# Moving the FFN transpose to another PSUM bank and reordering the per-trip schedule on the tensor, scalar and vector engines

A Trainium2 kernel in raw Bass, reviewed for correctness before it was run.

## The reference

~~~python
import numpy as np
import jax
import jax.numpy as jnp
def _softmax(x, axis=-1):
    return jax.nn.softmax(x, axis=axis)
def _gelu(x):
    return jax.nn.gelu(x, approximate=True)
def _silu(x):
    return jax.nn.silu(x)
def _sigmoid(x):
    return jax.nn.sigmoid(x)
def _layernorm(x, axis=-1, eps=1e-05):
    m = jnp.mean(x, axis=axis, keepdims=True)
    v = jnp.var(x, axis=axis, keepdims=True)
    return (x - m) / jnp.sqrt(v + eps)
def _scatter_add(tgt, idx, src, axis=0):
    return tgt.at[idx].add(src)
def _segment_sum(src, seg, n):
    return jax.ops.segment_sum(src, seg, n)
kernel_name = 'mk_flamingo_gated_d1_seqx_r4_aa0103'
def setup_inputs(seed: int=0):
    np.random.seed(seed)
    _w = jnp.asarray
    def _rec_inputs():
        import jax
        import jax.numpy as jnp
        _rk = jax.random.key(seed)
        x = 0.0003765 + 1 * jax.random.normal(jax.random.fold_in(_rk, 1), (128, 128, 256), jnp.float32)
        _lenS = 128 - jax.random.randint(jax.random.fold_in(_rk, 7), (128,), 0, max(1, 128 // 4) + 1, jnp.int32)
        _lenS2 = 128 - jax.random.randint(jax.random.fold_in(_rk, 8), (128,), 0, max(1, 128 // 4) + 1, jnp.int32)
        _ctx_1024P = jax.random.normal(jax.random.fold_in(_rk, 11), (128, 16, 256), jnp.float32)
        _ctx_1024c = jax.random.dirichlet(jax.random.fold_in(_rk, 511), 0.3 * jnp.ones((16,), jnp.float32), (128, 128))
        _ctx_1024t = jnp.einsum('bsk,bkd->bsd', _ctx_1024c, _ctx_1024P)
        _ctx_1024t = _ctx_1024t * jax.lax.rsqrt(jnp.mean(jnp.square(_ctx_1024t)) + 1e-12) * 0.953939
        ctx_1024 = -0.000292821 + 1.00034 * (_ctx_1024t + 0.3 * jax.random.normal(jax.random.fold_in(_rk, 611), (128, 128, 256), jnp.float32))
        _validS = jnp.arange(128)[None, :] < _lenS[:, None]
        _validS2 = jnp.arange(128)[None, :] < _lenS2[:, None]
        _causal = jnp.tril(jnp.ones((128, 128), dtype=bool))
        mask_1x1xSxS2_ik0 = jnp.where(jnp.broadcast_to(_validS2[0:1, None, None, :], (1, 1, 128, 128)), 0, 1).astype(jnp.int32)
        _g = jax.random.normal(jax.random.fold_in(_rk, 9001), (2, 1), jnp.float32)
        _g = jnp.sign(_g) * jnp.maximum(jnp.abs(_g), 1.0) + (_g == 0) * 1.0
        g_xattn = _g[0]
        g_ffn = _g[1]
        return (x, ctx_1024, mask_1x1xSxS2_ik0, g_xattn, g_ffn)
    x, ctx_1024, mask_1x1xSxS2_ik0, g_xattn, g_ffn = _rec_inputs()
    def _L0_xattn_setup():
        import jax, jax.numpy as jnp
        import numpy as np
        HEADS = 16
        key = jax.random.key(seed)
        ks = jax.random.split(key, 8)
        N, S, E = (2, 512, 256)
        scale = 1.0 / np.sqrt(E)
        inp = {'values': jax.random.normal(ks[0], (N, S, E), jnp.float32), 'keys': jax.random.normal(ks[1], (N, S, E), jnp.float32), 'query': jax.random.normal(ks[2], (N, S, E), jnp.float32), 'mask': jnp.tril(jnp.ones((1, 1, S, S), jnp.int32)), 'Wv': jax.random.normal(ks[3], (E, E), jnp.float32) * scale, 'bv': jnp.zeros((E,), jnp.float32), 'Wk': jax.random.normal(ks[4], (E, E), jnp.float32) * scale, 'bk': jnp.zeros((E,), jnp.float32), 'Wq': jax.random.normal(ks[5], (E, E), jnp.float32) * scale, 'bq': jnp.zeros((E,), jnp.float32), 'Wo': jax.random.normal(ks[6], (E, E), jnp.float32) * scale, 'bo': jnp.zeros((E,), jnp.float32)}
        return inp
    _L0_xattn_all = _L0_xattn_setup()
    _L0_xattn_in = {k: v for k, v in _L0_xattn_all.items() if k in ('Wv', 'bv', 'Wk', 'bk', 'Wq', 'bq', 'Wo', 'bo')}
    del _L0_xattn_all
    def _L0_ffn_setup():
        import jax, jax.numpy as jnp
        import numpy as np
        D_MODEL = 256
        key = jax.random.key(seed)
        k_x, k_w, k_a1, k_a2 = jax.random.split(key, 4)
        x = jax.random.normal(k_x, (4, 512, D_MODEL), dtype=jnp.float32)
        weight = jax.random.normal(k_w, (D_MODEL, D_MODEL), dtype=jnp.float32) * 0.02
        aux_weight1 = jax.random.normal(k_a1, (D_MODEL, D_MODEL), dtype=jnp.float32) * 0.02
        aux_weight2 = jax.random.normal(k_a2, (D_MODEL, D_MODEL), dtype=jnp.float32) * 0.02
        bias = jnp.zeros((D_MODEL,), dtype=jnp.float32)
        return {'x': x, 'weight': weight, 'aux_weight1': aux_weight1, 'aux_weight2': aux_weight2, 'bias': bias}
    _L0_ffn_all = _L0_ffn_setup()
    _L0_ffn_in = {k: v for k, v in _L0_ffn_all.items() if k in ('weight', 'aux_weight1', 'aux_weight2', 'bias')}
    del _L0_ffn_all
    return {'x': x, 'ctx_1024': ctx_1024, 'mask_1x1xSxS2_ik0': mask_1x1xSxS2_ik0, 'g_xattn': g_xattn, 'g_ffn': g_ffn, 'L0_xattn_Wv': _L0_xattn_in['Wv'], 'L0_xattn_bv': _L0_xattn_in['bv'], 'L0_xattn_Wk': _L0_xattn_in['Wk'], 'L0_xattn_bk': _L0_xattn_in['bk'], 'L0_xattn_Wq': _L0_xattn_in['Wq'], 'L0_xattn_bq': _L0_xattn_in['bq'], 'L0_xattn_Wo': _L0_xattn_in['Wo'], 'L0_xattn_bo': _L0_xattn_in['bo'], 'L0_ffn_weight': _L0_ffn_in['weight'], 'L0_ffn_aux_weight1': _L0_ffn_in['aux_weight1'], 'L0_ffn_aux_weight2': _L0_ffn_in['aux_weight2'], 'L0_ffn_bias': _L0_ffn_in['bias']}
def reference(x, ctx_1024, mask_1x1xSxS2_ik0, g_xattn, g_ffn, L0_xattn_Wv, L0_xattn_bv, L0_xattn_Wk, L0_xattn_bk, L0_xattn_Wq, L0_xattn_bq, L0_xattn_Wo, L0_xattn_bo, L0_ffn_weight, L0_ffn_aux_weight1, L0_ffn_aux_weight2, L0_ffn_bias):
    import jax
    import jax.numpy as jnp
    def _L0_xattn_ref(values, keys, query, mask, Wv, bv, Wk, bk, Wq, bq, Wo, bo):
        import jax, jax.numpy as jnp
        import numpy as np
        HEADS = 16
        N, Lq, E = query.shape
        H = HEADS
        D = E // H
        v = (values @ Wv + bv).reshape(N, -1, H, D)
        k = (keys @ Wk + bk).reshape(N, -1, H, D)
        q = (query @ Wq + bq).reshape(N, Lq, H, D)
        energy = jnp.einsum('nqhd,nkhd->nhqk', q, k)
        neg = jnp.finfo(energy.dtype).min
        energy = jnp.where(mask == 0, neg, energy)
        attn = jax.nn.softmax(energy / jnp.sqrt(jnp.asarray(D, energy.dtype)), axis=-1)
        out = jnp.einsum('nhqk,nkhd->nqhd', attn, v).reshape(N, Lq, E)
        return out @ Wo + bo
    def _L0_ffn_ref(x, weight, aux_weight1, aux_weight2, bias):
        import jax, jax.numpy as jnp
        import numpy as np
        D_MODEL = 256
        h = jnp.einsum('btc,cd->btd', x, weight)
        h = jnp.einsum('btc,cd->btd', h, aux_weight1)
        h = jnp.einsum('btc,cd->btd', h, aux_weight2)
        return jnp.tanh(h + bias)
    x = x + jnp.tanh(g_xattn[0]) * _L0_xattn_ref(ctx_1024, ctx_1024, _layernorm(x, axis=-1), mask_1x1xSxS2_ik0, L0_xattn_Wv, L0_xattn_bv, L0_xattn_Wk, L0_xattn_bk, L0_xattn_Wq, L0_xattn_bq, L0_xattn_Wo, L0_xattn_bo)
    x = x + jnp.tanh(g_ffn[0]) * _L0_ffn_ref(_layernorm(x, axis=-1), L0_ffn_weight, L0_ffn_aux_weight1, L0_ffn_aux_weight2, L0_ffn_bias)
    return x
_drawn_inputs = setup_inputs
def setup_inputs(seed=0):
    import zlib
    import numpy as np
    out = dict(_drawn_inputs(seed))
    spreads = {'L0_xattn_bv': (0.0, 0.1),
     'L0_xattn_bk': (0.0, 0.1),
     'L0_xattn_bq': (0.0, 0.1),
     'L0_xattn_bo': (0.0, 0.1),
     'L0_ffn_bias': (0.0, 0.1)}
    factors = {}
    for name, (base, spread) in spreads.items():
        noise = np.random.default_rng([zlib.crc32(name.encode()), seed]).standard_normal(out[name].shape)
        drawn = base * np.exp(spread * noise) if base else spread * noise
        out[name] = jnp.asarray(drawn.astype(out[name].dtype))
    for name, factor in factors.items():
        out[name] = (out[name] * factor).astype(out[name].dtype)
    return out
~~~

## The kernel before

This version passed the check below.

Parts that the change does not touch are left out, as marked.

~~~python
from contextlib import ExitStack
import concourse.bass as bass
from concourse import mybir
F32 = mybir.dt.float32
F32R = mybir.dt.float32r
BF16 = mybir.dt.bfloat16
I32 = mybir.dt.int32
ACT = mybir.ActivationFunctionType
ALU = mybir.AluOpType
AX = mybir.AxisListType
P = 128
E = 256
KT = E // P
H = 16
D = E // H
G = 4
ROWS = 2 * D
SLOTS = H // G
PAIR = 2
TOK = PAIR * P
X_RING = 8
Y_RING = 4
V_RING = 3
EPS = 1e-5
FAR = 2.0 ** 100
def gated_xattn_block(nc, x, ctx, mask, g_xattn, g_ffn, Wv, bv, Wk, bk, Wq, bq, Wo, bo,
                      W1, W2, W3, b_ffn, out):
    NP = x.shape[0] // PAIR
    NB = NP * PAIR
    END = NP - 6
# ... lines 31 to 33 left out
    with ExitStack() as stack:
        def sb(name, shape, dt=F32):
            return stack.enter_context(nc.sbuf_tensor(name, shape, dt))
        def psum(name, shape):
            return stack.enter_context(nc.psum_tensor(name, shape, F32))
        def sem(name):
            return stack.enter_context(nc.semaphore(name))
# ... lines 41 to 46 left out
        w1_s, w2_s, w3_s = (sb(n, [P, KT, E]) for n in ("w1_s", "w2_s", "w3_s"))
        wq_s, wk_s, wv_s, wo_s, wf_s = (sb(n, [P, 2, KT, E], F32R) for n in ("wq_s", "wk_s", "wv_s", "wo_s", "wf_s"))
        bq_c, bk_c, bv_c = (sb(n, [P, KT]) for n in ("bq_c", "bk_c", "bv_c"))
        parity, one_row = sb("parity", [P, 2]), sb("one_row", [P, KT, 2])
        q_scale = sb("q_scale", [P, 2])
        q_bias, k_bias = sb("q_bias", [P, KT, 2]), sb("k_bias", [P, KT, 2])
        bv_wide = sb("bv_wide", [P, KT, P])
        bo_raw, bo_wide, bf_wide = sb("bo_raw", [1, E]), sb("bo_wide", [P, E]), sb("bf_wide", [P, E])
        ones_row = sb("ones_row", [1, P])
        c_eps, c_minus_half = sb("c_eps", [P, 2 * PAIR]), sb("c_minus_half", [P, 2 * PAIR])
        gates, tgates = sb("gates", [P, 2]), sb("tgates", [P, 2])
        x_in = [sb(f"x_in{i}", [P, PAIR, E]) for i in range(X_RING)]
        ctx_in = [sb(f"ctx_in{i}", [P, PAIR, E]) for i in range(2)]
        ctx_T = sb("ctx_T", [P, KT, TOK])
        xn, yn = sb("xn", [P, PAIR, E]), sb("yn", [P, PAIR, E])
        xT, cT, yT, aT = (sb(n, [P, 2, KT, TOK], F32R) for n in ("xT", "cT", "yT", "aT"))
        q_aug = [sb(f"q_aug{i}", [P, PAIR, SLOTS, P]) for i in range(2)]
        k_aug = [sb(f"k_aug{i}", [P, PAIR, SLOTS, P]) for i in range(2)]
        v_ones = [sb(f"v_ones{i}", [P, PAIR, H, 2 * D]) for i in range(V_RING)]
        neg_max = [sb(f"neg_max{i}", [P, D + P]) for i in range(2)]
        probs = [sb(f"probs{i}", [P, G, SLOTS, P]) for i in range(2)]
        a_den = [sb(f"a_den{i}", [P, 2, KT, PAIR, P]) for i in range(2)]
        a_rows, den_wide, a_norm = (sb(n, [P, KT * TOK]) for n in ("a_rows", "den_wide", "a_norm"))
        den, den_r = sb("den", [P, 32]), sb("den_r", [P, 32])
        y = [sb(f"y{i}", [P, PAIR, E]) for i in range(Y_RING)]
        th = sb("th", [P, PAIR, E])
        stat6 = sb("stat6", [P, 2, PAIR, 6])
        stat2 = [sb(f"stat2{i}", [P, 2, PAIR, 2]) for i in range(2)]
        ln_t = sb("ln_t", [P, 5, 2 * PAIR])
        ln_v = sb("ln_v", [P, 5, PAIR])
        wT_s, w23_s, w123_s, wo_g = y[1], y[2], y[3], yn
        scratch_a = nc.dram_tensor("scratch_a", [2, P, KT * TOK], F32, kind="Internal").ap()
        scratch_r = nc.dram_tensor("scratch_r", [2 * G, KT * TOK], F32, kind="Internal").ap()
        ps_s = psum("ps_s", [P, G, SLOTS, P])
        ps_x = psum("ps_x", [P, SLOTS, P])
        ps_m = [psum(f"ps_m{i}", [P, 512]) for i in range(3)]
        BANK = {"xT": 0, "k": 0, "q": 1, "v": 1, "yT": 0, "o": 2, "f": 2}
        def bank(name, p):
            if p == 0 and name == "xT":
                return ps_m[2]
            if p == 0 and name == "v":
                return ps_x[:].rearrange("p s q -> p (s q)")
            if p >= NP - 3 and name == "o" or p == NP - 1 and name == "yT":
                return ps_m[1]
            return ps_m[0 if p == NP - 1 and name == "f" else BANK[name]]
        x_landed = [sem(f"x_landed{i}") for i in range(X_RING)]
        ctx_landed = [sem(f"ctx_landed{i}") for i in range(2)]
        y_stored = [sem(f"y_stored{i}") for i in range(Y_RING)]
        wk_landed, wq_landed, wv_landed, qk_bias_landed, mask_landed, gates_landed = (sem(n) for n in (
            "wk_landed", "wq_landed", "wv_landed", "qk_bias_landed", "mask_landed", "gates_landed"))
        ffn_landed, out_landed, bf_landed = sem("ffn_landed"), sem("out_landed"), sem("bf_landed")
        sa_landed, a_landed, den_landed, r_landed, wide_landed = (sem(n) for n in (
            "sa_landed", "a_landed", "den_landed", "r_landed", "wide_landed"))
        consts_ready, zeros_ready, ones_ready, spreads_ready, scales_ready, biases_ready = (sem(n) for n in (
            "consts_ready", "zeros_ready", "ones_ready", "spreads_ready", "scales_ready", "biases_ready"))
        w_high, wk_ready, wq_ready, wv_ready, far_ready, far_turned, farT_ready = (sem(n) for n in (
            "w_high", "wk_ready", "wq_ready", "wv_ready", "far_ready", "far_turned", "farT_ready"))
        product_done, product_kept, gates_ready, out_weight, bias_done, bo_ready, out_high, wo_ready, wf_ready, bv_ready = (
            sem(n) for n in ("product_done", "product_kept", "gates_ready", "out_weight", "bias_done", "bo_ready", "out_high",
                             "wo_ready", "wf_ready", "bv_ready"))
        (ctx_turned, cT_high, cT_ready, xT_done, xT_high, xT_ready, yT_done, yT_high, yT_ready, k_done, k_ready, q_done,
         q_ready, v_done, v_ready, o_done, y_ready, f_done, f_kept, f_biased, th_ready, th_gated, res_ready, stat1_ready,
         stat2_ready, recip_ready, a_norm_ready, aT_high, aT_ready, x_biased) = (sem(n) for n in (
             "ctx_turned", "cT_high", "cT_ready", "xT_done", "xT_high", "xT_ready", "yT_done", "yT_high", "yT_ready", "k_done",
             "k_ready", "q_done", "q_ready", "v_done", "v_ready", "o_done", "y_ready", "f_done", "f_kept", "f_biased", "th_ready",
             "th_gated", "res_ready", "stat1_ready", "stat2_ready", "recip_ready", "a_norm_ready", "aT_high", "aT_ready",
             "x_biased"))
        xn_ready, yn_ready = sem("xn_ready"), sem("yn_ready")
        (s_done, max_ready, max_turned, q_ready2, t_done, t_masked, probs_ready, pv_done, a_ready) = (sem(n) for n in (
            "s_done", "max_ready", "max_turned", "q_ready2", "t_done", "t_masked", "probs_ready", "pv_done", "a_ready"))
        ln_step, ln_v_step, dve_step = sem("ln_step"), sem("ln_v_step"), sem("dve_step")
        IDENT = 2
        RSTD = 8
        block = stack.enter_context(nc.Block())
        def wait(eng, semaphore, value):
            if value > 0:
                eng.wait_ge(semaphore, value)
        def is_pair(p):
            return 0 <= p < NP
        def is_batch(i):
            return 0 <= i < NB
        def yn_of(p):
            return ctx_in[0] if p == NP - 1 else yn
        def yT_of(p):
            return xT if p == NP - 1 else yT
        def th_of(p):
            return xn if p == NP - 1 else th
        def flat(a):
            return a.rearrange("p a b -> p (a b)")
        def heads_of(slot):
            return [(j, (slot // 2) * 2 * G + 2 * j + slot % 2) for j in range(G)]
        @block.sync
        def _(sp):
# ... lines 140 to 143 left out
            def load_x(p):
                wait(sp, y_ready, p - X_RING + 1)
                sp.dma_start(x_in[p % X_RING][:], x_v[:, p]).then_inc(x_landed[p % X_RING], 16)
            def load_ctx(p):
# ... lines 148 to 167 left out
            def wo_rows(src, m):
                return src.rearrange("(m j a d) n -> m a j d n", m=KT, a=2, d=D)[m]
            def load_later():
                for dst, src in ((w2_s, W2), (w3_s, W3), (w1_s, W1)):
# ... lines 172 to 210 left out
            for t in range(NP):
                if is_pair(t - 7):
                    store(t - 7)
                if t > 0 and is_pair(t + 2):
                    load_ctx(t + 2)
                if is_pair(t - 2):
# ... lines 217 to 245 left out
        def _(pool):
# ... lines 247 to 252 left out
            def rstd(run):
# ... lines 254 to 269 left out
                pool.wait_ge(ln_step, RSTD * run + 7)
                nc.gpsimd.tensor_scalar(nm, a, -1.0, None, ALU.mult).then_inc(ln_step, 1)
                pool.wait_ge(ln_step, RSTD * run + 8)
            def normalise(which, dst, src, ready):
# ... lines 274 to 281 left out
            def normalise_y(p):
                wait(pool, yT_done, p)
                pool.wait_ge(y_ready, p + 1)
                normalise(1, yn, y[p % Y_RING], yn_ready)
            def add_out_bias(p):
# ... lines 287 to 291 left out
            def low_of_ctx(p):
                pool.wait_ge(cT_high, p + 1)
                nc.gpsimd.tensor_tensor(flat(cT[:, 1]), flat(ctx_T[:]), flat(cT[:, 0]), ALU.subtract).then_inc(cT_ready, 1)
            def divide_a(p):
                pool.wait_ge(a_landed, 16 * (p + 1))
# ... lines 297 to 324 left out
            for t in range(NP):
                if t > 0 and is_pair(t + 1):
                    low_of_ctx(t + 1)
                if is_pair(t - 6):
# ... lines 329 to 338 left out
                    pool.wait_ge(stat1_ready, t + 3)
                if is_pair(t - 4):
                    pool.wait_ge(stat2_ready, t - 3)
                rstd(t + 2)
                if is_pair(t + 2):
                    normalise_x(t + 2)
                if is_pair(t - 4):
                    normalise_y(t - 4)
                if is_pair(t - 3):
                    low_of_a(t - 3)
            for p in range(NP - 4, NP - 1):
                pool.wait_ge(stat2_ready, p + 1)
                rstd(p + 6)
                normalise_y(p)
            pool.wait_ge(ln_v_step, 1)
            nc.gpsimd.tensor_tensor(ln_v[:, 1, :], ln_v[:, 0, :], c_minus_half[:, 0:PAIR], ALU.pow).then_inc(ln_v_step, 1)
        @block.tensor
        def _(pe):
            PARTS = ((0, 0), (0, 1), (1, 0))
            TERMS = [(k, a, b) for k in range(KT) for a, b in PARTS]
            def transposes(dst, src):
                for k in range(KT):
                    for b in range(PAIR):
                        last = nc.tensor.transpose(dst[:, k * TOK + b * P:k * TOK + (b + 1) * P], src[:, b, k * P:(k + 1) * P], ident[:])
                return last
            def project_T(dst, w, src):
                for m in range(KT):
                    for n, (k, a, b) in enumerate(TERMS):
                        last = nc.tensor.matmul(dst[:, m * TOK:(m + 1) * TOK], w[:, a, k, m * P:(m + 1) * P], src[:, b, k, :],
                                                start=(n == 0), stop=(n == len(TERMS) - 1))
                return last
            def project(dst, src, w):
                for i in range(PAIR):
                    for n, (k, a, b) in enumerate(TERMS):
                        last = nc.tensor.matmul(dst[:, i * E:(i + 1) * E], src[:, a, k, i * P:(i + 1) * P], w[:, b, k, :],
                                                start=(n == 0), stop=(n == len(TERMS) - 1))
                return last
            def turn_x(p):
                wait(pe, k_ready, p)
                pe.wait_ge(xn_ready, PAIR * (p + 1))
                transposes(bank("xT", p), xn).then_inc(xT_done, 1)
            def turn_y(p):
                if p + 6 < NP:
                    pe.wait_ge(xT_ready, p + 7)
                else:
                    pe.wait_ge(k_ready, NP)
                wait(pe, yT_ready, p if p < NP - 1 else 0)
                pe.wait_ge(yn_ready, PAIR * (p + 1))
                transposes(bank("yT", p), yn_of(p)).then_inc(yT_done, 1)
            def make_k(p):
                if p == 0:
                    pe.wait_ge(wk_ready, 1)
                if p > 0:
                    pe.wait_ge(xT_ready, p + 1)
                wait(pe, yT_ready, p - 5)
                pe.wait_ge(cT_ready, p + 1)
                project_T(bank("k", p), wk_s, cT).then_inc(k_done, 1)
            def make_q(p):
                if p == 0:
                    pe.wait_ge(wq_ready, 1)
                if p == 1:
                    pe.wait_ge(q_ready, 1)
                if p > 1:
                    pe.wait_ge(v_ready, p)
                pe.wait_ge(cT_ready, p + 1)
                pe.wait_ge(xT_ready, p + 1)
                project_T(bank("q", p), wq_s, xT).then_inc(q_done, 1)
            def make_v(p):
                if p == 0:
                    pe.wait_ge(wv_ready, 1)
                if p > 0:
                    pe.wait_ge(q_ready, p + 1)
                project(bank("v", p), cT, wv_s).then_inc(v_done, 1)
            def make_o(p):
                if p == 0:
                    pe.wait_ge(wo_ready, 1)
                if p < END + 2:
                    wait(pe, f_kept, p - 1)
                elif p == END + 2:
                    pe.wait_ge(f_biased, p - 1)
                else:
                    pe.wait_ge(v_ready, NP)
                    pe.wait_ge(y_ready, p)
                pe.wait_ge(aT_ready, p + 1)
                project(bank("o", p), aT, wo_s).then_inc(o_done, 1)
            def make_f(p):
                if p == 0:
                    pe.wait_ge(wf_ready, 1)
                if p < NP - 4:
                    pe.wait_ge(y_ready, p + 2)
                elif p < NP - 1:
                    pe.wait_ge(f_biased, p)
                pe.wait_ge(yT_ready, p + 1)
                project(bank("f", p), yT_of(p), wf_s).then_inc(f_done, 1)
            def scores(i):
                p, n = i // 2, i % 2
                pe.wait_ge(k_ready, p + 1)
                pe.wait_ge(q_ready, p + 1)
                wait(pe, t_masked, i - 1)
                for s in range(SLOTS):
                    for j in range(G):
                        rows = slice(j * ROWS, (j + 1) * ROWS)
                        nc.tensor.matmul(ps_s[:, j, s, :], q_aug[p % 2][rows, n, s, :], k_aug[p % 2][rows, n, s, :],
                                         start=(s == 0), stop=False, tile_position=(j * ROWS, 0), skip_group_check=True)
# ... lines 443 to 449 left out
            def turn_max(i):
                pe.wait_ge(max_ready, i + 1)
                if i == 0:
                    pe.wait_ge(farT_ready, 1)
                wait(pe, a_ready, i - 2 if i < NB - 1 else i - 1)
                for a in range(2):
                    last = nc.tensor.transpose(ps_x[:, a, :], neg_max[i % 2][:, a * D:a * D + P], ident[:])
# ... lines 457 to 467 left out
            def weigh_values(i):
                p, n = i // 2, i % 2
                pe.wait_ge(v_ready, p + 1)
                pe.wait_ge(probs_ready, i + 1)
                pe.wait_ge(q_ready2, i + 3 if i < NB - 3 else min(i + 2, NB))
                wait(pe, a_ready, i)
                for s in range(SLOTS):
# ... lines 475 to 478 left out
            def turn_weight(w):
                for k in range(KT):
                    for j in range(KT):
                        last = nc.tensor.transpose(ps_m[2][:, j * E + k * P:j * E + (k + 1) * P], w[:, k, j * P:(j + 1) * P], ident[:])
                last.then_inc(product_done, 1)
            def multiply(w_T, rhs):
                for m in range(KT):
                    for k in range(KT):
                        last = nc.tensor.matmul(ps_m[2][:, m * E:(m + 1) * E], w_T[:, k, m * P:(m + 1) * P], rhs[:, k, :],
                                                start=(k == 0), stop=(k == KT - 1))
                last.then_inc(product_done, 1)
            def product(stage):
                if stage == 0:
                    pe.wait_ge(v_ready, 1)
                    pe.wait_ge(ffn_landed, 16 * 3)
                    turn_weight(w2_s)
                if stage == 1:
                    pe.wait_ge(product_kept, 1)
                    multiply(wT_s, w3_s)
                if stage == 2:
                    pe.wait_ge(product_kept, 2)
                    turn_weight(w1_s)
                if stage == 3:
                    pe.wait_ge(product_kept, 3)
                    multiply(wT_s, w23_s)
                if stage == 4:
                    pe.wait_ge(product_kept, 4)
                    pe.wait_ge(out_landed, 16 * (4 * KT + 1))
                    pe.wait_ge(bv_ready, 1)
                    pe.wait_ge(ones_ready, 1)
                    o = ps_m[2][:, 0:E]
                    nc.tensor.matmul(o, ones_row[:], bo_raw[:], start=True, stop=False)
                    for k in range(KT):
                        last = nc.tensor.matmul(o, bv_wide[:, k, :], wo_raw[:, k, :], start=False, stop=(k == KT - 1))
                    last.then_inc(bias_done, 1)
            pe.wait_ge(consts_ready, IDENT)
            make_k(0)
            turn_x(0)
            make_v(0)
            make_q(0)
            pe.wait_ge(v_ready, 1)
            pe.wait_ge(far_ready, 1)
            nc.tensor.transpose(ps_x[:, 0, :], far[:], ident[:]).then_inc(far_turned, 1)
            turn_x(1)
            for t in range(NP):
                for half in range(2):
                    i = 2 * t + half
                    if is_batch(i - 1):
                        turn_max(i - 1)
                    if is_batch(i):
                        scores(i)
                    if is_batch(i - 3):
                        weigh_values(i - 3)
                    if i == NB - 1:
                        weigh_values(i - 2)
                    if half == 0:
                        if is_pair(t - 4):
                            make_o(t - 4)
                        if is_pair(t - 5):
                            turn_y(t - 5)
                        if t < 4:
                            make_q(t + 1)
                            make_k(t + 1)
                    else:
                        if is_pair(t + 1):
                            make_v(t + 1)
                    if is_batch(i - 1):
                        scores_T(i - 1)
                    if half == 0:
                        if t >= 4 and is_pair(t + 1):
                            make_q(t + 1)
                            make_k(t + 1)
                    else:
                        if is_pair(t - 5):
                            make_f(t - 5)
                        if is_pair(t + 2):
                            turn_x(t + 2)
                    product(i)
            y4, y3, y2, y1, last = (NP - n for n in range(5, 0, -1))
            turn_max(NB - 1)
            scores_T(NB - 1)
            weigh_values(NB - 2)
            make_o(y3)
            turn_y(y4)
            weigh_values(NB - 1)
            make_o(y2)
            make_f(y4)
            turn_y(y3)
            make_o(y1)
            make_f(y3)
            turn_y(y2)
            make_f(y2)
            make_o(last)
            turn_y(y1)
            make_f(y1)
            turn_y(last)
            make_f(last)
        @block.scalar
        def _(act):
            def high(dst, src, done, count, ready):
                act.wait_ge(done, count)
                nc.scalar.activation(flat(dst[:, 0]), src, ACT.Copy).then_inc(ready, 1)
            def high_of_ctx(p):
                wait(act, k_done, p)
                wait(act, v_done, p)
                high(cT, flat(ctx_T[:]), ctx_turned, p + 1, cT_high)
            def high_of_x(p):
                wait(act, q_done, p)
                high(xT, bank("xT", p)[:], xT_done, p + 1, xT_high)
            def high_of_y(p):
                wait(act, f_done, p if p < NP - 1 else 0)
                high(yT_of(p), bank("yT", p)[:], yT_done, p + 1, yT_high)
            def high_of_a(p):
                wait(act, o_done, p)
# ... lines 593 to 599 left out
            def spread_k(p):
                act.wait_ge(k_done, p + 1)
                wait(act, t_done, 2 * (p - 1))
                spread(k_aug[p % 2], bank("k", p), parity, k_bias, k_ready)
            def spread_q(p):
                act.wait_ge(q_done, p + 1)
                wait(act, t_done, 2 * (p - 1))
                spread(q_aug[p % 2], bank("q", p), q_scale, q_bias, q_ready)
            def keep_v(p):
                if p < V_RING:
                    act.wait_ge(ones_ready, p + 2)
                act.wait_ge(v_done, p + 1)
                wait(act, pv_done, 2 * (p - V_RING + 1))
                nc.scalar.activation(v_ones[p % V_RING][:].rearrange("p n h c -> p (n h) c")[:, :, 0:D],
                                     bank("v", p)[:].rearrange("p (g d) -> p g d", d=D), ACT.Copy).then_inc(v_ready, 1)
            def exponents(i):
                act.wait_ge(t_masked, i + 1)
# ... lines 617 to 624 left out
            def keep_f(p):
                act.wait_ge(f_done, p + 1)
                wait(act, res_ready, p)
                nc.scalar.activation(flat(th[:]), bank("f", p)[:], ACT.Copy).then_inc(f_kept, 1)
            def tanh(p):
                act.wait_ge(f_biased, p + 1)
                nc.scalar.activation(flat(th_of(p)[:]), flat(th_of(p)[:]), ACT.Tanh).then_inc(th_ready, 1)
            def gate(p):
                act.wait_ge(th_ready, p + 1)
                nc.scalar.activation(flat(th[:]), flat(th[:]), ACT.Copy, scale=tgates[:, 1:2]).then_inc(th_gated, 1)
            def load_rows(dst, src, landed):
                for k in range(KT):
                    nc.scalar.dma_start(dst[:, k, :], src.rearrange("(a k r) n -> k a r n", k=KT, r=32)[k]).then_inc(landed, 16)
            def split(dst, src, landed, count):
                act.wait_ge(landed, 16 * count)
                nc.scalar.activation(flat(dst[:, 0]), flat(src[:]), ACT.Copy).then_inc(w_high, 1)
            load_rows(wk_raw, Wk, wk_landed)
            load_rows(wv_raw, Wv, wv_landed)
            high_of_ctx(0)
            split(wk_s, wk_raw, wk_landed, KT)
            split(wq_s, wq_raw, wq_landed, 1)
            split(wv_s, wv_raw, wv_landed, KT)
            high_of_x(0)
            act.wait_ge(biases_ready, 1)
            spread_k(0)
            keep_v(0)
            spread_q(0)
            high_of_ctx(1)
            high_of_x(1)
            act.wait_ge(gates_landed, 16 * 2)
            nc.scalar.activation(tgates[:], gates[:], ACT.Tanh).then_inc(gates_ready, 1)
            for t in range(NP):
                if is_batch(2 * t - 2):
                    exponents(2 * t - 2)
                if is_batch(2 * t - 3):
                    keep_a(2 * t - 3)
                if is_pair(t - 6):
                    tanh(t - 6)
                    gate(t - 6)
                if is_pair(t - 5):
                    high_of_y(t - 5)
                if is_pair(t + 1):
                    spread_q(t + 1)
                if is_batch(2 * t - 1):
                    exponents(2 * t - 1)
                if is_pair(t + 1):
                    spread_k(t + 1)
                    keep_v(t + 1)
                if is_batch(2 * t - 2):
                    keep_a(2 * t - 2)
                if t == NP - 1:
                    keep_a(2 * t - 1)
                if is_pair(t - 3):
                    high_of_a(t - 3)
                if is_pair(t + 2):
                    high_of_ctx(t + 2)
                if is_pair(t - 5) and t - 5 < END:
                    keep_f(t - 5)
                if is_pair(t + 2):
                    high_of_x(t + 2)
                if t == 2:
                    act.wait_ge(out_weight, 1)
                    for dst, src in ((wo_s, wo_g), (wf_s, w123_s)):
                        nc.scalar.activation(flat(dst[:, 0]), flat(src[:]), ACT.Copy).then_inc(out_high, 1)
            y4, y3, y2, y1, last = (NP - n for n in range(5, 0, -1))
            exponents(NB - 2)
            tanh(END)
            keep_a(NB - 2)
            exponents(NB - 1)
            high_of_a(y2)
            high_of_y(y4)
            keep_a(NB - 1)
            high_of_a(y1)
            high_of_y(y3)
            tanh(y4)
            tanh(y3)
            high_of_y(y2)
            high_of_a(last)
            tanh(y2)
            high_of_y(y1)
            tanh(y1)
            high_of_y(last)
            tanh(last)
        @block.vector
        def _(dve):
            def setup_spreads():
# ... lines 711 to 718 left out
            def setup_biases():
                dve.wait_ge(spreads_ready, 1)
                nc.vector.tensor_copy(ident_4[:], ident_sum[:])
                dve.wait_ge(qk_bias_landed, 16 * 2)
                nc.vector.tensor_scalar(q_scale[:], parity[:], float(D) ** -0.5, None, ALU.mult).then_inc(scales_ready, 1)
                wide = [P, KT, 2]
                nc.vector.tensor_tensor(k_bias[:], bk_c[:].unsqueeze(2).to_broadcast(wide), parity[:].unsqueeze(1).to_broadcast(wide),
# ... lines 726 to 741 left out
            def keep_product(stage):
                if stage < 4:
                    dst = (wT_s, w23_s, wT_s, w123_s)[stage]
                    dve.wait_ge(product_done, stage + 1)
                    nc.vector.tensor_copy(flat(dst[:]), ps_m[2][:]).then_inc(product_kept, 1)
                if stage == 0:
                    dve.wait_ge(out_landed, 16 * (4 * KT + 1))
                    nc.vector.tensor_copy(bv_wide[:], bv_c[:].unsqueeze(2).to_broadcast([P, KT, P])).then_inc(bv_ready, 1)
                if stage == 3:
                    dve.wait_ge(gates_ready, 1)
                    nc.vector.tensor_scalar(flat(wo_g[:]), flat(wo_raw[:]), tgates[:, 0:1], None, ALU.mult).then_inc(out_weight, 1)
                if stage == 4:
                    dve.wait_ge(bias_done, 1)
                    nc.vector.tensor_scalar(bo_wide[:], ps_m[2][:, 0:E], tgates[:, 0:1], None, ALU.mult).then_inc(bo_ready, 1)
            def low(dst, src, high_ready, count, ready):
                dve.wait_ge(high_ready, count)
                nc.vector.tensor_tensor(flat(dst[:, 1]), src, flat(dst[:, 0]), ALU.subtract).then_inc(ready, 1)
            def turn_ctx(p):
                dve.wait_ge(ctx_landed[p % 2], 16 * G * (p // 2 + 1))
                wait(dve, cT_ready, p)
                nc.vector.transpose(ctx_T[:].rearrange("p k (g c) -> p g k c", c=32),
                                    ctx_in[p % 2][:].rearrange("p n (b k r) -> p (n b) k r", k=KT, r=32)).then_inc(ctx_turned, 1)
            def low_of_ctx(p):
                low(cT, flat(ctx_T[:]), cT_high, p + 1, cT_ready)
            def low_of_x(p):
                low(xT, bank("xT", p)[:], xT_high, p + 1, xT_ready)
            def low_of_y(p):
                low(yT_of(p), bank("yT", p)[:], yT_high, p + 1, yT_ready)
            steps = [0]
            def moments(which, src, dst, ready):
# ... lines 772 to 778 left out
                last.then_inc(ready, 1)
            def moments_of_x(p):
                dve.wait_ge(x_landed[p % X_RING], 16 * (p // X_RING + 1))
                wait(dve, ln_step, RSTD * (p - 1))
                wait(dve, stat1_ready, p)
                moments(0, x_in[p % X_RING], stat2[p % 2], stat1_ready)
            def maxima(i):
# ... lines 786 to 788 left out
                nc.vector.tensor_reduce(out_v, ps_s[:], AX.X, ALU.max, negate=True).then_inc(max_ready, 1)
            def append_max(i):
                dve.wait_ge(max_turned, i + 1)
                q = q_aug[i // 2 % 2][:, i % 2].rearrange("p (m a) q -> p m (a q)", a=2)
# ... lines 793 to 800 left out
            def add_residual(p):
                dve.wait_ge(o_done, p + 1)
                dve.wait_ge(x_biased, p + 1)
                wait(dve, y_stored[p % Y_RING], 16 * (p // Y_RING))
                nc.vector.tensor_tensor(flat(y[p % Y_RING][:]), bank("o", p)[:], flat(x_in[p % X_RING][:]), ALU.add).then_inc(y_ready, 1)
            def moments_of_y(p):
                dve.wait_ge(y_ready, p + 1)
                dve.wait_ge(ln_step, RSTD * (p + 5))
                moments(1, y[p % Y_RING], stat2[p % 2], stat2_ready)
# ... lines 810 to 820 left out
            def bias_f(p):
# ... lines 822 to 824 left out
                if END < p < NP - 1:
                    dve.wait_ge(res_ready, p)
                nc.vector.tensor_tensor(flat(th_of(p)[:]).rearrange("p (a b) -> p a b", a=PAIR), bank("f", p)[:].rearrange("p (a b) -> p a b", a=PAIR),
                                        bf_wide[:].unsqueeze(1).to_broadcast([P, PAIR, E]), ALU.add).then_inc(f_biased, 1)
            def finish_last(p):
# ... lines 830 to 832 left out
            def normalise_last_y(p):
# ... lines 834 to 847 left out
                dve.wait_ge(ln_v_step, 7)
                nc.vector.tensor_scalar(nm, a, -1.0, None, ALU.mult).then_inc(ln_v_step, 1)
                dve.wait_ge(ln_v_step, 8)
                for i in range(PAIR):
                    nc.vector.tensor_scalar(yn_of(p)[:, i, :], y[p % Y_RING][:, i, :], r[:, i:i + 1], nm[:, i:i + 1],
                                            ALU.mult, ALU.add).then_inc(yn_ready, 1)
            for i in range(2):
                nc.vector.memset(stat2[i][:].rearrange("p a b c -> p (a b c)"), 1.0)
            setup_spreads()
            moments_of_x(0)
            turn_ctx(0)
            low_of_ctx(0)
            rest(wk_s, wk_raw, w_high, 1, wk_ready)
            setup_biases()
            rest(wq_s, wq_raw, w_high, 2, wq_ready)
            rest(wv_s, wv_raw, w_high, 3, wv_ready)
            moments_of_x(1)
            low_of_x(0)
            setup_mask()
            moments_of_x(2)
            turn_ctx(1)
            low_of_ctx(1)
            low_of_x(1)
            keep_far()
            dve.wait_ge(zeros_ready, 2)
            for t in range(NP):
                if is_batch(2 * t - 1):
                    append_max(2 * t - 1)
                if t > 0 and is_pair(t + 1):
                    low_of_x(t + 1)
                if is_batch(2 * t):
                    maxima(2 * t)
                if is_pair(t - 4):
                    add_residual(t - 4)
                if is_pair(t - 5):
                    low_of_y(t - 5)
                if is_batch(2 * t - 1):
                    mask_transposed(2 * t - 1)
                keep_product(2 * t)
                if is_pair(t + 2):
                    turn_ctx(t + 2)
                if is_batch(2 * t):
                    append_max(2 * t)
                if is_pair(t - 4):
                    moments_of_y(t - 4)
                if is_batch(2 * t + 1):
                    maxima(2 * t + 1)
                if is_pair(t - 2):
                    reciprocals(t - 2)
                if is_pair(t + 3):
                    moments_of_x(t + 3)
                if is_batch(2 * t):
                    mask_transposed(2 * t)
                keep_product(2 * t + 1)
                if t == 2:
                    rest(wo_s, wo_g, out_high, 1, wo_ready)
                    rest(wf_s, w123_s, out_high, 2, wf_ready)
            y4, y3, y2, y1, last = (NP - n for n in range(5, 0, -1))
            append_max(NB - 1)
            bias_f(END)
            mask_transposed(NB - 1)
            divide_last_a(y2)
            reciprocals(y1)
            add_residual(y3)
            moments_of_y(y3)
            low_of_last_a(y2)
            finish_last(END)
            low_of_y(y4)
            divide_last_a(y1)
            add_residual(y2)
            moments_of_y(y2)
            low_of_last_a(y1)
            bias_f(y4)
            reciprocals(last)
            low_of_y(y3)
            finish_last(y4)
            add_residual(y1)
            moments_of_y(y1)
            bias_f(y3)
            low_of_y(y2)
            divide_last_a(last)
            finish_last(y3)
            bias_f(y2)
            low_of_last_a(last)
            add_residual(last)
            moments_of_y(last)
            normalise_last_y(last)
            low_of_y(y1)
            finish_last(y2)
            bias_f(y1)
            low_of_y(last)
            finish_last(y1)
            bias_f(last)
            finish_last(last)
_INS = ["x", "ctx_1024", "mask_1x1xSxS2_ik0", "g_xattn", "g_ffn", "L0_xattn_Wv", "L0_xattn_bv", "L0_xattn_Wk",
        "L0_xattn_bk", "L0_xattn_Wq", "L0_xattn_bq", "L0_xattn_Wo", "L0_xattn_bo", "L0_ffn_weight",
        "L0_ffn_aux_weight1", "L0_ffn_aux_weight2", "L0_ffn_bias"]
def kernel(**inputs):
# ... lines 946 to 950 left out
    for name in _INS:
        a = np.ascontiguousarray(inputs[name])
        arrays[f"in_{name}"] = a
        args.append(nc.dram_tensor(f"in_{name}", a.shape, mybir.dt.from_np(a.dtype), kind="ExternalInput").ap())
    shape = np.shape(inputs["x"])
    args.append(nc.dram_tensor("out_0", shape, F32, kind="ExternalOutput").ap())
    gated_xattn_block(nc, *args)
    r = run_bass_kernel_spmd(nc, [arrays], core_ids=[0])
    return r.results[0]["out_0"]
~~~

## The change

The transposed second layer norm (`yT`) leaves bank 0, which it shared with `xT` and `k`, and joins `o` and `f` in bank 2 for every pair handled in the main loop. `make_k` therefore no longer waits on `yT_ready`. The value projection is issued as two halves around `scores_T`, so the tensor engine has work while the vector engine finishes its maxima. The scalar and vector queues are reordered to match: `high_of_y`, `low_of_y`, `keep_v` and `moments_of_x` move later, while `moments_of_y` and `append_max` move earlier.

~~~diff
--- before.py
+++ after.py
@@ -79,17 +79,19 @@
         scratch_r = nc.dram_tensor("scratch_r", [2 * G, KT * TOK], F32, kind="Internal").ap()
         ps_s = psum("ps_s", [P, G, SLOTS, P])
         ps_x = psum("ps_x", [P, SLOTS, P])
         ps_m = [psum(f"ps_m{i}", [P, 512]) for i in range(3)]
-        BANK = {"xT": 0, "k": 0, "q": 1, "v": 1, "yT": 0, "o": 2, "f": 2}
+        BANK = {"xT": 0, "k": 0, "q": 1, "v": 1, "yT": 2, "o": 2, "f": 2}
         def bank(name, p):
             if p == 0 and name == "xT":
                 return ps_m[2]
             if p == 0 and name == "v":
                 return ps_x[:].rearrange("p s q -> p (s q)")
             if p >= NP - 3 and name == "o" or p == NP - 1 and name == "yT":
                 return ps_m[1]
-            return ps_m[0 if p == NP - 1 and name == "f" else BANK[name]]
+            if p >= NP - 5 and name == "yT" or p == NP - 1 and name == "f":
+                return ps_m[0]
+            return ps_m[BANK[name]]
         x_landed = [sem(f"x_landed{i}") for i in range(X_RING)]
         ctx_landed = [sem(f"ctx_landed{i}") for i in range(2)]
         y_stored = [sem(f"y_stored{i}") for i in range(Y_RING)]
         wk_landed, wq_landed, wv_landed, qk_bias_landed, mask_landed, gates_landed = (sem(n) for n in (
@@ -366,10 +368,10 @@
                     for n, (k, a, b) in enumerate(TERMS):
                         last = nc.tensor.matmul(dst[:, m * TOK:(m + 1) * TOK], w[:, a, k, m * P:(m + 1) * P], src[:, b, k, :],
                                                 start=(n == 0), stop=(n == len(TERMS) - 1))
                 return last
-            def project(dst, src, w):
-                for i in range(PAIR):
+            def project(dst, src, w, batch=None):
+                for i in range(PAIR) if batch is None else [batch]:
                     for n, (k, a, b) in enumerate(TERMS):
                         last = nc.tensor.matmul(dst[:, i * E:(i + 1) * E], src[:, a, k, i * P:(i + 1) * P], w[:, b, k, :],
                                                 start=(n == 0), stop=(n == len(TERMS) - 1))
                 return last
@@ -377,21 +379,20 @@
                 wait(pe, k_ready, p)
                 pe.wait_ge(xn_ready, PAIR * (p + 1))
                 transposes(bank("xT", p), xn).then_inc(xT_done, 1)
             def turn_y(p):
-                if p + 6 < NP:
-                    pe.wait_ge(xT_ready, p + 7)
+                if p < NP - 5:
+                    pe.wait_ge(y_ready, p + 2)
                 else:
                     pe.wait_ge(k_ready, NP)
-                wait(pe, yT_ready, p if p < NP - 1 else 0)
+                    wait(pe, yT_ready, p if p < NP - 1 else 0)
                 pe.wait_ge(yn_ready, PAIR * (p + 1))
                 transposes(bank("yT", p), yn_of(p)).then_inc(yT_done, 1)
             def make_k(p):
                 if p == 0:
                     pe.wait_ge(wk_ready, 1)
                 if p > 0:
                     pe.wait_ge(xT_ready, p + 1)
-                wait(pe, yT_ready, p - 5)
                 pe.wait_ge(cT_ready, p + 1)
                 project_T(bank("k", p), wk_s, cT).then_inc(k_done, 1)
             def make_q(p):
                 if p == 0:
@@ -402,14 +403,17 @@
                     pe.wait_ge(v_ready, p)
                 pe.wait_ge(cT_ready, p + 1)
                 pe.wait_ge(xT_ready, p + 1)
                 project_T(bank("q", p), wq_s, xT).then_inc(q_done, 1)
-            def make_v(p):
+            def make_v(p, i):
                 if p == 0:
                     pe.wait_ge(wv_ready, 1)
+                    pe.wait_ge(cT_ready, 1)
                 if p > 0:
                     pe.wait_ge(q_ready, p + 1)
-                project(bank("v", p), cT, wv_s).then_inc(v_done, 1)
+                last = project(bank("v", p), cT, wv_s, i)
+                if i == PAIR - 1:
+                    last.then_inc(v_done, 1)
             def make_o(p):
                 if p == 0:
                     pe.wait_ge(wo_ready, 1)
                 if p < END + 2:
@@ -513,9 +517,10 @@
                     last.then_inc(bias_done, 1)
             pe.wait_ge(consts_ready, IDENT)
             make_k(0)
             turn_x(0)
-            make_v(0)
+            make_v(0, 0)
+            make_v(0, 1)
             make_q(0)
             pe.wait_ge(v_ready, 1)
             pe.wait_ge(far_ready, 1)
             nc.tensor.transpose(ps_x[:, 0, :], far[:], ident[:]).then_inc(far_turned, 1)
@@ -533,23 +538,25 @@
                         weigh_values(i - 2)
                     if half == 0:
                         if is_pair(t - 4):
                             make_o(t - 4)
-                        if is_pair(t - 5):
-                            turn_y(t - 5)
                         if t < 4:
                             make_q(t + 1)
                             make_k(t + 1)
                     else:
+                        if is_pair(t - 5):
+                            turn_y(t - 5)
                         if is_pair(t + 1):
-                            make_v(t + 1)
+                            make_v(t + 1, 0)
                     if is_batch(i - 1):
                         scores_T(i - 1)
                     if half == 0:
                         if t >= 4 and is_pair(t + 1):
                             make_q(t + 1)
                             make_k(t + 1)
                     else:
+                        if is_pair(t + 1):
+                            make_v(t + 1, 1)
                         if is_pair(t - 5):
                             make_f(t - 5)
                         if is_pair(t + 2):
                             turn_x(t + 2)
@@ -660,23 +667,24 @@
                     keep_a(2 * t - 3)
                 if is_pair(t - 6):
                     tanh(t - 6)
                     gate(t - 6)
-                if is_pair(t - 5):
-                    high_of_y(t - 5)
                 if is_pair(t + 1):
                     spread_q(t + 1)
                 if is_batch(2 * t - 1):
                     exponents(2 * t - 1)
                 if is_pair(t + 1):
                     spread_k(t + 1)
-                    keep_v(t + 1)
+                if is_pair(t - 5):
+                    high_of_y(t - 5)
                 if is_batch(2 * t - 2):
                     keep_a(2 * t - 2)
                 if t == NP - 1:
                     keep_a(2 * t - 1)
                 if is_pair(t - 3):
                     high_of_a(t - 3)
+                if is_pair(t + 1):
+                    keep_v(t + 1)
                 if is_pair(t + 2):
                     high_of_ctx(t + 2)
                 if is_pair(t - 5) and t - 5 < END:
                     keep_f(t - 5)
@@ -878,28 +886,27 @@
                 if is_batch(2 * t):
                     maxima(2 * t)
                 if is_pair(t - 4):
                     add_residual(t - 4)
-                if is_pair(t - 5):
-                    low_of_y(t - 5)
+                    moments_of_y(t - 4)
                 if is_batch(2 * t - 1):
                     mask_transposed(2 * t - 1)
                 keep_product(2 * t)
+                if is_batch(2 * t):
+                    append_max(2 * t)
                 if is_pair(t + 2):
                     turn_ctx(t + 2)
-                if is_batch(2 * t):
-                    append_max(2 * t)
-                if is_pair(t - 4):
-                    moments_of_y(t - 4)
                 if is_batch(2 * t + 1):
                     maxima(2 * t + 1)
                 if is_pair(t - 2):
                     reciprocals(t - 2)
-                if is_pair(t + 3):
-                    moments_of_x(t + 3)
+                if is_pair(t - 5):
+                    low_of_y(t - 5)
                 if is_batch(2 * t):
                     mask_transposed(2 * t)
                 keep_product(2 * t + 1)
+                if is_pair(t + 3):
+                    moments_of_x(t + 3)
                 if t == 2:
                     rest(wo_s, wo_g, out_high, 1, wo_ready)
                     rest(wf_s, w123_s, out_high, 2, wf_ready)
             y4, y3, y2, y1, last = (NP - n for n in range(5, 0, -1))
~~~

## The check

The check is the build for the chip, then a run in the instruction-level simulator with its race detector on. The run must end, and the outputs must be finite and agree with the reference within bounds. The ways it can end:

A. it passes
B. a data race: two accesses to the same memory (SBUF, PSUM or DRAM) that nothing orders, a PSUM bank conflict among them
C. a semaphore race: a wait that different increments can meet, or an increment or clear that is not ordered with a wait and can change what the wait sees
D. deadlock or hang: instructions wait on each other for ever, whether the build finds the cycle, the simulator stops, or the run times out
E. NaN or inf turns up in an output or on the way
F. wrong values: finite, but they differ from the reference by more than the check allows
G. a read of memory that was never written or still holds another tile's data, or an access out of bounds
H. the build refuses the kernel: no space, an operand or instruction that the hardware rules do not allow, or a check of the builder such as low-precision accumulation
I. the chip stops the program with an error

## The review, before the run

With 128 batches, NP = 64, NB = 128 and END = 58.

**Bank 2 (now `o`, `yT`, `f`).** PE order per trip is o(t-4), yT(t-5), f(t-5).
- `turn_y(p)` waits `y_ready, p + 2`, so add_residual(p+1) has read o(p+1).
- `make_f(p)` waits `yT_ready, p + 1`. `low_of_y(p)` posts that after waiting on `yT_high`, so both readers of yT(p) are done.
- `make_o(p)` waits `f_kept, p - 1`, so f(p-2) has been copied out.
- o(1) over o(0) has no `f_kept` wait. It is covered by `aT_ready` 2, which Pool posts after its `stat2_ready` 1 wait.

This is safe.

**Bank 0.** `turn_x(p)` waits `k_ready, p`, and `make_k(p)` waits `xT_ready, p + 1`. The first yT in bank 0 is p = 59, in the tail behind `k_ready, NP`. Dropping the `yT_ready` wait from `make_k` is sound.

**Bank 1.** Both halves of `make_v` wait `q_ready, p + 1`, and only the second posts `v_done`. The first group closes with `stop` before the second starts. By the Trainium skill's PSUM page, a start clears written bits and leaves the data, so the first half survives.

**SBUF reuse.** `high_of_y` still waits `f_done, p`, `high_of_ctx` waits `v_done`, and `normalise_y` waits `yT_done, p`. The moved moments keep their `ln_step` guards, and `stat2` parity still holds.

**Queue order, ordinary trip.** Act runs `high_of_y(t-5)` before `keep_a(2t-2)`. PE half 1 runs turn_max(2t), scores(2t+1), weigh_values(2t-2), turn_y(t-5). weigh_values(2t-2) needs `a_ready` 2t-2, so keep_a(2t-3), which Act issues before `high_of_y`. There is no cycle. `low_of_y(t-5)` before `mask_transposed(2t)` is also fine, because PE reaches `turn_y` before `scores_T(2t)`. `keep_v` behind `high_of_a` only delays the next trip's `make_q`.

**Queue order, last trip (least trust).** At t = 63, i = 127 = NB-1, PE has an extra call before `turn_y`: `if i == NB - 1: weigh_values(i - 2)`. The PE order is weigh_values(124), weigh_values(125), turn_y(58).

- weigh_values(125) executes `wait(pe, a_ready, i)`, so it needs `a_ready` ≥ 125, which means keep_a(0..124). The body of `keep_a` is not shown, but the waits in `turn_max` and `weigh_values` fit one increment per batch.
- Act's order at t = 63 is exponents(124), keep_a(123), tanh/gate(57), exponents(125), high_of_y(58), keep_a(124), keep_a(125).
- Before high_of_y(58), `a_ready` is therefore 124.
- high_of_y(58) waits `yT_done` ≥ 59 through `high(..., yT_done, p + 1, yT_high)`. That increment comes from turn_y(58).
- turn_y(58) sits behind weigh_values(125) in PE's in-order stream.

The cycle is: PE weigh_values(125) → Act keep_a(124) → Act high_of_y(58) → PE turn_y(58) → PE weigh_values(125). No other engine increments `a_ready` or `yT_done`, so nothing breaks it.

The earlier version escaped because `turn_y` ran in half 0, ahead of the extra call, and `high_of_y` came early in the Act trip. Two moves, each harmless in trips 5 to 62, close the loop only where the epilogue pulls one batch forward. Pool then stops in normalise_y(59) on `yT_done` 59, and DVE stops in low_of_y(58).

A repair would put `turn_y` before the extra `weigh_values`, or `high_of_y` after the last trip's `keep_a` calls.

**Other faults.** The arithmetic, shapes and dtypes are unchanged. No race was found in the trips that complete before the stop.

Chances: A 4, B 4, C 1, D 88, E 0.5, F 1, G 0.5, H 0.5, I 0.5.

Forecast: D.

## The result

The version deadlocked.

~~~text
DeadlockException: Deadlock detected!
simulate(): machine quiescent with 42 timeline(s) still parked — deadlock:
  core 0 I-1555: parked on SemWait { wait: SyncWait { sync_type: semaphore, id: 191, ant_name: Some("a_ready"), wait_mode: sem_ge_imm, wait_value: Some(126), wait_reg: None }, receive_overhead_ns: 0 }
  core 0 I-19190: parked on DeviceAcquire { device: Engine { engine: PE, component: WAIT_STAGE }, role: OTHER, parts: DeviceParts { mask: 65535, mode: 0 } }
  core 0 I-19190: parked on SemWait { wait: SyncWait { sync_type: semaphore, id: 191, ant_name: Some("a_ready"), wait_mode: sem_ge_imm, wait_value: Some(125), wait_reg: None }, receive_overhead_ns: 29 }
  core 0 I-19191: parked on DeviceAcquire { device: Engine { engine: PE, component: WAIT_STAGE }, role: OTHER, parts: DeviceParts { mask: 65535, mode: 0 } }
  core 0 I-19192: parked on DeviceAcquire { device: Engine { engine: PE, component: WAIT_STAGE }, role: OTHER, parts: DeviceParts { mask: 65535, mode: 0 } }
  core 0 I-19193: parked on DeviceAcquire { device: Engine { engine: PE, component: WAIT_STAGE }, role: OTHER, parts: DeviceParts { mask: 65535, mode: 0 } }
  core 0 I-19194: parked on DeviceAcquire { device: Engine { engine: PE, component: WAIT_STAGE }, role: OTHER, parts: DeviceParts { mask: 65535, mode: 0 } }
  core 0 I-19195: parked on DeviceAcquire { device: Engine { engine: PE, component: WAIT_STAGE }, role: OTHER, parts: DeviceParts { mask: 65535, mode: 0 } }
  core 0 I-19196: parked on DeviceAcquire { device: Engine { engine: PE, component: WAIT_STAGE }, role: OTHER, parts: DeviceParts { mask: 65535, mode: 0 } }
  core 0 I-19197: parked on DeviceAcquire { device: Engine { engine: PE, component: WAIT_STAGE }, role: OTHER, parts: DeviceParts { mask: 65535, mode: 0 } }
  core 0 I-19198: parked on DeviceAcquire { device: Engine { engine: PE, component: ISSUE_QUEUE }, role: OTHER, parts: DeviceParts { mask: 65535, mode: 0 } }
  core 0 I-22266: parked on SemWait { wait: SyncWait { sync_type: semaphore, id: 157, ant_name: Some("yT_done"), wait_mode: sem_ge_imm, wait_value: Some(59), wait_reg: None }, receive_overhead_ns: 8 }
  core 0 I-22268: parked on DeviceAcquire { device: Engine { engine: Activation, component: WAIT_STAGE }, role: OTHER, parts: DeviceParts { mask: 65535, mode: 0 } }
  core 0 I-25172: parked on SemWait { wait: SyncWait { sync_type: semaphore, id: 158, ant_name: Some("yT_high"), wait_mode: sem_ge_imm, wait_value: Some(59), wait_reg: None }, receive_overhead_ns: 7 }
[cut]
~~~

## The repair

A later version passed the same check. Against the failing version:

~~~diff
--- before.py
+++ after.py
@@ -528,29 +528,29 @@
             for t in range(NP):
                 for half in range(2):
                     i = 2 * t + half
                     if is_batch(i - 1):
                         turn_max(i - 1)
                     if is_batch(i):
                         scores(i)
                     if is_batch(i - 3):
                         weigh_values(i - 3)
-                    if i == NB - 1:
-                        weigh_values(i - 2)
                     if half == 0:
                         if is_pair(t - 4):
                             make_o(t - 4)
                         if t < 4:
                             make_q(t + 1)
                             make_k(t + 1)
                     else:
                         if is_pair(t - 5):
                             turn_y(t - 5)
+                        if t == NP - 1:
+                            weigh_values(i - 2)
                         if is_pair(t + 1):
                             make_v(t + 1, 0)
                     if is_batch(i - 1):
                         scores_T(i - 1)
                     if half == 0:
                         if t >= 4 and is_pair(t + 1):
                             make_q(t + 1)
                             make_k(t + 1)
                     else:
~~~

## Which parts matter

Each of these was run through the same check:

- only the part of the repair at lines 537 to 538 (from `if i == NB - 1:`) of the failing version: deadlocked, as before
- only the part of the repair at lines 548 to 548 (from `if is_pair(t + 1):`) of the failing version: deadlocked, as before

## Why

With x of 128 rows, `NP` is 64, `NB` 128, `END` 58. The fault lies in trip t = 63.

**PE, half 1 (i = 127), in code order:**
1. turn_max(126), scores(127), weigh_values(124).
2. `if i == NB - 1:` / `weigh_values(i - 2)`, which is weigh_values(125). It executes `wait(pe, a_ready, i)`, so it needs `a_ready` 125.
3. turn_y(58), which posts `yT_done` 59.

**Act, in code order:**
1. exponents(124), keep_a(123), tanh(57), gate(57), exponents(125).
2. high_of_y(58), which waits `yT_done` 59.
3. keep_a(124), then keep_a(125).

The waits printed fit one `a_ready` increment per `keep_a`; its body is left out. When Act reaches high_of_y(58), 124 increments have been made. PE at step 2 therefore waits for keep_a(124), behind Act's step 2. Act's step 2 waits for turn_y(58), behind PE's step 2. That is the cycle.

**The tool's message.** I-19190, with later instructions queued behind it for PE's wait stage, needs `a_ready` 125. Among the PE lines printed, only weigh_values(125) asks for that value. I-22266 needs `yT_done` 59, and I-22268 near it is queued on Activation, which fits high_of_y(58). I-25172 needs `yT_high` 59, which is DVE's low_of_y(58), a bystander. I-1555 needs `a_ready` 126, the increment of keep_a(125); its code is left out, and it too is a victim.

**Which part of the change did it.** In the passing version `turn_y` ran in half 0, ahead of the extra call. The change moved it to half 1, behind that call. This move on PE is enough to close a cycle.

The move of `high_of_y` on Act did not create it. In the old Act order it already stood before `keep_a(2 * t - 2)`. It also stood before `exponents(2 * t - 1)`, so the PE move alone would have blocked weigh_values(125) on `probs_ready` as well (not run). The Act move only leaves `a_ready` as the wait that fails.

Earlier trips escape because the extra call exists only at i = 127. There weigh_values(2t-2) needs `a_ready` 2t-2, whose keep_a(2t-3) precedes `high_of_y`.

**The repair** moves weigh_values(125) from before `turn_y` to after it. turn_y(58) needs `y_ready` 60, from add_residual(59), and `yn_ready` 118, from the trip before. Neither depends on `a_ready` 125. Act then passes high_of_y(58) and runs keep_a(124), and PE continues. No wait is dropped, so this is a cure.

The two parts are the halves of one move, and each alone deadlocked:
- Adding the later call while the early one stays leaves the cycle as it was.
- Deleting the early call leaves weigh_values(125) issued nowhere, since the tail issues only 126 and 127. turn_max(127), the first call of the tail, then needs `a_ready` 126, as does weigh_values(126) behind it, and keep_a(125) cannot be expected to give that increment. The tool text of that run is not printed, and the waits of `keep_a` are left out, so this reading rests on the call counts.

The new bank for `yT`, the split `make_v`, and the DVE and remaining Act reordering are the same in the failing and the repaired version. The cycle traced above runs through none of them.

**Not settled:** the tool's list is cut at 14 of 42 entries, so where Pool stopped is not shown.

## On a chip

A chip would hang too: the waits are real semaphore waits on PE and Act, and no other increment in the printed code can meet them. The Trainium skill's "Debugging Trainium Hangs" page gives an unsatisfiable set of semaphore waits as a cause of kernel hangs; a chip run is not shown.

## The review in hindsight

The review was right, and the predicted waits match the tool: `a_ready` 125 on PE, `yT_done` 59 on Act, `yT_high` 59 on DVE. The deciding step was to trace the last trip apart from the ordinary one: "PE has an extra call before `turn_y`". The first repair it offered is the one that passed.

There is one real flaw. It said the earlier version escaped because `turn_y` ran in half 0 "and `high_of_y` came early in the Act trip", and that "Two moves" close the loop. Early was no protection: in the old Act order `high_of_y` already stood ahead of `keep_a(2 * t - 2)`, and ahead of `exponents(2 * t - 1)` as well. Setting the old Act order beside the new PE order shows that the PE move alone closes a cycle.

The review also named `a_ready` without closing weigh_values(125)'s `q_ready2` wait of 127. The DVE order closes it if append_max posts one `q_ready2` per batch, as the counts suggest (its increment is left out): append_max(126) comes before low_of_y(58). Its claim that Pool stops in normalise_y(59) is neither confirmed nor refuted by the cut list.

## What to carry to other kernels

When a call moves within an in-order engine queue, trace separately every trip with a conditional extra call, above all the last trip, where an epilogue pulls work forward. For each wait the moved call now stands behind, find the instruction that posts it, and check that this instruction does not itself stand behind a wait on the moved call. To name the cause, combine the old order of one engine with the new order of the other: a move that merely accompanies the fault may have no part in it.
